# A change to a kernel

A Trainium2 kernel in raw Bass. Each change is traced through the code before it is run; then its result is given, and at the end why.

## The inputs

From the reference program:

~~~python
kernel_name = 'mk_conv_preact_d4_conv_nhwc128_r2_ac10bd'
~~~

The reference program's inputs, by name, type and shape:

~~~text
x: float32 [1, 192, 192, 64]
L0_conv_norm_w: float32 [64]
L0_conv_norm_b: float32 [64]
L0_conv_left_w: float32 [64, 64]
L0_conv_left_b: float32 [64]
L0_conv_right_w: float32 [64, 64]
L0_conv_right_b: float32 [64]
L0_conv_lgate_w: float32 [64, 64]
L0_conv_lgate_b: float32 [64]
L0_conv_rgate_w: float32 [64, 64]
L0_conv_rgate_b: float32 [64]
L0_conv_ogate_w: float32 [64, 64]
L0_conv_ogate_b: float32 [64]
L0_conv_ton_w: float32 [64]
L0_conv_ton_b: float32 [64]
L0_conv_out_w: float32 [64, 64]
L0_conv_out_b: float32 [64]
L1_conv_ln1_g: float32 [64]
L1_conv_ln1_b: float32 [64]
L1_conv_W_proj: float32 [64, 256]
L1_conv_W_gate: float32 [64, 64]
L1_conv_ln2_g: float32 [64]
L1_conv_ln2_b: float32 [64]
L1_conv_W_ab: float32 [64, 64]
L2_conv_ln_w: float32 [64]
L2_conv_ln_b: float32 [64]
L2_conv_w1: float32 [512, 64]
L2_conv_w2: float32 [64, 256]
L3_conv_mask: float32 [1, 192, 192]
L3_conv_norm_g: float32 [64]
L3_conv_norm_b: float32 [64]
L3_conv_norm_out_g: float32 [64]
L3_conv_norm_out_b: float32 [64]
L3_conv_Wa: float32 [64, 64]
L3_conv_ba: float32 [64]
L3_conv_Wb: float32 [64, 64]
L3_conv_bb: float32 [64]
L3_conv_Wga: float32 [64, 64]
L3_conv_bga: float32 [64]
L3_conv_Wgb: float32 [64, 64]
L3_conv_bgb: float32 [64]
L3_conv_Wo: float32 [64, 64]
L3_conv_bo: float32 [64]
L3_conv_Wgo: float32 [64, 64]
L3_conv_bgo: float32 [64]
~~~

## The kernel

This version passes the check below. Parts that the changes do not touch are left out, as marked.

~~~python
from contextlib import ExitStack
import numpy as np
import concourse.bass as bass
from concourse import mybir
F32 = mybir.dt.float32
BF16 = mybir.dt.bfloat16
ALU = mybir.AluOpType
ACT = mybir.ActivationFunctionType
AX = mybir.AxisListType
P = 128
N = 192
C = 64
U = 8
ROW = U * C
TILES = N * N // (P * U)
# ... lines 16 to 24 left out
PAIRS = U // 2
# ... lines 26 to 33 left out
HID = 256
FP8_MAX = 448.0
# ... lines 36 to 40 left out
RING = 4
# ... lines 42 to 45 left out
def pipeline(eng, stages, n=TILES, t0=0):
    leads = [stage[0] for stage in stages]
    turn = RING if any(len(stage) > 2 for stage in stages) else 2
    first, start, end = t0 - max(leads), t0 + 2 - min(leads), t0 + n - min(leads)
    turns = 0
    def step(i, buffer, which):
        for lead, f, *ring in stages:
            if which(lead):
                t, m = i(lead), buffer + lead
                f(t, m % 2, m % RING) if ring else f(t, m % 2)
    def peeled(i):
        step(lambda lead: i + lead, i, lambda lead: t0 <= i + lead < t0 + n)
    for i in range(first, start):
        peeled(i)
    if turns:
        with eng.Fori(start, start + turn * (turns - 1) + 1, turn) as i:
            for j in range(turn):
                step(lambda lead: i + (j + lead), start + j, lambda lead: True)
    for i in range(start + turn * turns, end):
        peeled(i)
def wait_free(eng, semaphore, value):
    if not (isinstance(value, int) and value <= 0):
        eng.wait_ge(semaphore, value)
def build(nc, x_in, weights, biases, norms, mask, mlp_norm, w1, w2, out, layers=4):
    with ExitStack() as ctx:
        def sb(name, shape, dt=F32):
            return ctx.enter_context(nc.sbuf_tensor(name, shape, dt))
        def sem(name):
            return ctx.enter_context(nc.semaphore(name))
# ... lines 75 to 78 left out
        work = sb("work", [P, 11264])
        def part(buf, lo, n, bufs=2):
            return buf[:, lo:lo + n * bufs].rearrange("p (b f) -> p b f", b=bufs)
        xin, _, _, xn, xnT = (part(work, 1024 * k, ROW) for k in range(5))
        normed = part(work, 1024, ROW, RING)
        sig = part(work, 6144, U * 3 * C)
        wbias = work[:, 9216:9216 + 3 * (PROJ + C)].rearrange("p (q e) -> p q e", q=3)
        wpair = work[:, 10368:10368 + 2 * (PROJ + C)]
        b_rows = work[:, 0:B_SLOTS * BLK * N].rearrange("p (b s k n) -> p b s k n", b=B_SLOTS, s=2, k=BLK // 2)
        xres, gate = part(work, 0, ROW, RING), part(work, 8192, ROW, RING)
        xn_out = part(work, 2048, ROW, RING)
        xnew, shifted, squares = (part(work, 5120 + 1024 * k, ROW) for k in range(3))
        acc = work[:, 6144:6144 + ROW]
        x_all = pairs[:].rearrange("p a c n -> p (a c n)")[:, 0:TILES * ROW].rearrange("p (t f) -> p t f", t=TILES)
        wide = pairs[:].rearrange("p a c n -> p (a c n)")
        h_norm, h_pre, h_act, h_scaled, h_added = (part(wide, 1024 * k, ROW) for k in range(5))
        h_magic = part(wide, 5120, ROW // 2).bitcast(BF16)
        q_in = part(wide, 6144, ROW // 2).bitcast(BF16)
        hidden = part(wide, 0, U * HID, RING)
# ... lines 98 to 106 stand in the diff
        fold_tmp = wide[:, 24576:24576 + PROJ + C]
        ident = sb("ident", [P, P])
        ident16 = sb("ident16", [P, P], BF16)
        ones = sb("ones", [P, P])
        half_power = sb("half_power", [P, U])
        wfold = sb("wfold", [P, 3, PROJ + C])
        nrm = sb("nrm", [P, 3, 4])
        nrm_d = sb("nrm_d", [P, 3, 2])
        mlp_wb = sb("mlp_wb", [P, 2, C])
        mask_sb = sb("mask_sb", [P, COLS])
        mask_t = sb("mask_t", [P, 2, U])
        stats = sb("stats", [P, 2, PAIRS, 6])
        ln_s = sb("ln_s", [P, 2, 3, U])
# ... lines 120 to 125 stand in the diff
        anchor = sb("anchor", [P, C])
        gn_mean = sb("gn_mean", [P, C])
        gn_rstd = sb("gn_rstd", [P, C])
        gn_s = sb("gn_s", [P, 8, GROUPS])
        gn_roots = sb("gn_roots", [P, GROUPS])
        w1s = sb("w1s", [P, 3, 2 * HID], BF16)
        w2s = sb("w2s", [P, 3, 2 * C], BF16)
# ... lines 133 to 143 stand in the diff
         ln_step,
         shift_step,
         var_ready,
         rstd_ready,
# ... lines 148 to 155 left out
         gate_stored,
# ... lines 157 to 163 left out
         xnew_stored,
         shift_ready,
         sq_ready,
         sums_ready,
         input_acc, input_summed,
         gn_step, gn_var, gn_pow,
         gn_picked, gn_spread, gn_ready,
# ... lines 171 to 182 stand in the diff
        res_loaded = [res_loaded] + [sem(f"sem_res_{k}") for k in range(1, RING)]
        x_whole = [sem(f"sem_whole_{k}") for k in range(len(WHOLE))]
        tri_before = {l: sum(k in TRIANGLES for k in range(l)) for l in range(5)}
        def x_base(l):
            return TILES * l
        def sum_base(l):
            return TILES * (l + 1)
# ... lines 190 to 218 left out
        def _(sp):
            def load_natural(dst, t, free0, signal):
                sp.dma_start(tokens(dst)[0:64], free0[0]).then_inc(signal, 16)
                sp.dma_start(tokens(dst)[64:P], free0[1]).then_inc(signal, 16)
# ... lines 223 to 253 left out
            sp.dma_start(x_all[:, 0, :], x_in[0]).then_inc(x_whole[0], 16)
            sp.dma_start(wfold[:], weights).then_inc(s_params, 16)
            sp.dma_start(nrm[:], norms).then_inc(s_params, 16)
            sp.dma_start(wbias, biases.partition_broadcast(P)).then_inc(s_params, 16)
            sp.dma_start(mlp_wb[:], mlp_norm.partition_broadcast(P)).then_inc(s_params, 16)
            sp.dma_start(mask_sb[:], mask).then_inc(s_params, 16)
            sp.wait_ge(s_const, 1)
            sp.dma_start(wq_raw[:, 0:512], w1).then_inc(s_params, 16)
            sp.dma_start(wq_raw[0:C, 512:768], w2).then_inc(s_params, 16)
            for k, (lo, hi) in enumerate(WHOLE[1:]):
                sp.dma_start(x_all[:, lo:hi, :], x_in[lo:hi].rearrange("t p f -> p t f")).then_inc(x_whole[k + 1], 16)
            def load_x(l, t, b, part_b):
                wait_free(sp, x_centred, x_base(l) + t - 1)
                for dst, src in rows_of(xin[:, b, :], x_source(l, t, part_b)):
                    sp.dma_start(dst, src).then_inc(x_loaded[b], 16)
            def load_residual(l, q, t, r, part_b):
                wait_free(sp, xnew_ready, x_base(l) + t - 3)
                for dst, src in rows_of(xres[:, r, :], x_source(l, t, part_b)):
                    sp.dma_start(dst, src).then_inc(res_loaded[r], 16)
                sp.dma_start(gate[:, r, :], gate_dram[TILES * q + t]).then_inc(res_loaded[r], 16)
            def load_residual_mlp(l, t, b):
# ... lines 275 to 280 stand in the diff
                    sp.dma_start(dst, src).then_inc(xnew_stored[b], 16)
            for l in range(layers):
                if l:
                    for b in range(2):
                        sp.wait_ge(xnew_stored[b], all_landed(X_STORES, l))
                if l in TRIANGLES:
                    q = TRIANGLES[l]
                    def input_stages(part_b, t0):
                        return [(0, lambda t, b: load_x(l, t + t0, b, part_b))]
                    by_part(input_stages, l == 1)
                    sp.wait_ge(pair_stored, 2 * TILES * (q + 1))
                    for k in range(BLOCKS):
                        if k >= B_SLOTS:
                            sp.wait_ge(chan_done, CHANNEL_PAIRS * (BLOCKS * q + k - B_SLOTS + 1))
                        load_b_rows(sp, k, 0)
                    sp.wait_ge(chan_done, CHANNEL_PAIRS * BLOCKS * (q + 1))
                    for b in range(2):
                        sp.wait_ge(gate_stored[b], 8 * TILES * (q + 1))
                    def output_stages(part_b, t0):
                        return [(3, lambda t, b, r: load_residual(l, q, t + t0, r, part_b), RING),
# ... lines 301 to 309 stand in the diff
        @block.gpsimd
        def _(pool):
            pool.memset(wq_raw[:, 512:768], 0.0).then_inc(s_const, 1)
            pool.memset(ident[:], 0.0).then_inc(s_const, 1)
            pool.memset(ident16[:], 0.0).then_inc(s_const, 1)
# ... lines 315 to 318 left out
            for m in (ident, ident16):
                pool.affine_select(out=m[:], in_=m[:], compare_op=ALU.not_equal, fill=1.0, base=0,
                                   pattern=[[-1, P]], channel_multiplier=1).then_inc(s_const, 1)
            def shift(src, r, b):
                wait_free(pool, sums_ready, r - 1)
                pool.tensor_tensor(tokens(shifted[:, b, :]), tokens(src), over_tokens(anchor[:]), ALU.subtract)\
# ... lines 325 to 335 left out
            def centre(l, t, b, r):
                if isinstance(t, int) and t < FIRST:
                    return
                pool.wait_ge(x_loaded[b], tile_landed(X_LOADS, l, t, b))
# ... lines 340 to 345 left out
            def scale(l, t, b, r):
                pool.wait_ge(x_centred, x_base(l) + t + 1)
                if isinstance(t, int) and t == 0:
                    pool.wait_ge(gn_ready, l + 1)
                pool.tensor_tensor(tokens(normed[:, r, :]), tokens(normed[:, r, :]), over_tokens(gn_rstd[:]), ALU.mult)\
                    .then_inc(x_scaled, 1)
# ... lines 352 to 358 left out
            def update_mlp(l, t, b):
                pool.wait_ge(prod_ready, x_base(l) + t + 1)
                wait_free(pool, xnew_stored[b], tile_landed(X_STORES, l, t - 2, b))
                pool.tensor_tensor(xnew[:, b, :], prod_m[:, b, :], xres_m[:, b, :], ALU.add).then_inc(xnew_ready, 1)
# ... lines 363 to 385 left out
        def _(dve):
            dve.wait_ge(anchor_sum, 1)
            dve.tensor_reduce(gn_s[:, 7, :], ps[:, 0, :].rearrange("p (u g e) -> p g u e", u=U, e=2), AX.XY, ALU.add)\
                .then_inc(anchor_step, 1)
            dve.wait_ge(anchor_step, 1)
            dve.tensor_scalar(anchor[:].rearrange("p (g e) -> p g e", e=2),
                              gn_s[:, 7, :].unsqueeze(2).to_broadcast([P, GROUPS, 2]),
                              1.0 / (P * U * 2), None, ALU.mult).then_inc(anchor_ready, 1)
            dve.wait_ge(s_params, 16 * 7)
            dve.tensor_scalar(mlp_wb[:, 0, :], mlp_wb[:, 0, :], ROOT_C, None, ALU.mult)
            def chain(ins, n):
                ins.then_inc(s_quant, 1)
                dve.wait_ge(s_quant, n)
            w1_rows = lambda ap: ap[:, 0:512].rearrange("p (k c) -> p k c", k=4)
            chain(dve.tensor_reduce(wscale[:, 0, 0:4], w1_rows(wq_raw)[:, :, 0:C], AX.X, ALU.max,
                                    apply_absolute_value=True), 1)
            chain(dve.tensor_reduce(wscale[:, 0, 4:5], wq_raw[:, 512:768], AX.X, ALU.max,
# ... lines 403 to 418 stand in the diff
                dve.wait_ge(s_fold, step)
                dve.tensor_scalar(fold_tmp[:, 0:PROJ], wfold[:, q, 0:PROJ], nrm_d[:, q, 0:1], None, ALU.mult)
                dve.tensor_scalar(fold_tmp[:, PROJ:], wfold[:, q, PROJ:], nrm_d[:, q, 1:2], None, ALU.mult).then_inc(s_fold, 1)
                dve.tensor_scalar(wfold[:, q, 0:PROJ], wfold[:, q, 0:PROJ], nrm[:, q, 0:1], ROOT_C, ALU.mult, ALU.mult)
                dve.tensor_scalar(wfold[:, q, PROJ:], wfold[:, q, PROJ:], nrm[:, q, 2:3], ROOT_C, ALU.mult, ALU.mult).then_inc(s_fold, 1)
                dve.wait_ge(s_fold_pe, q + 1)
                dve.tensor_tensor(fold_tmp, ps[:, 1, 0:PROJ + C], wbias[:, q, :], ALU.add).then_inc(s_fold, 1)
                dve.wait_ge(s_fold, step + 3)
                dve.scalar_tensor_tensor(out=wfold[:, q, :], in0=fold_tmp, scalar=ROOT_C / C, in1=wfold[:, q, :],
                                         op0=ALU.mult, op1=ALU.add).then_inc(s_fold, 1)
            dve.wait_ge(s_quant_pe, 1)
            n = 9
            for bank, dst, width in ((2, w1s, 2 * HID), (3, w2s, 2 * C)):
                rest = w_rest[:, 0:width]
                n += 5
                chain(dve.tensor_copy(dst[:, 0, :], ps[:, bank, 0:width]), n - 4)
                chain(dve.tensor_tensor(rest, ps[:, bank, 0:width], dst[:, 0, :], ALU.subtract), n - 3)
# ... lines 436 to 442 stand in the diff
                    dve.tensor_tensor(acc, x_all[:, 0, :], x_all[:, 1, :], ALU.add).then_inc(input_acc, 1)
                else:
                    dve.wait_ge(input_acc, t - 1)
                    dve.tensor_tensor(acc, acc, whole_tile(t), ALU.add).then_inc(input_acc, 1)
            pipeline(dve, [(0, accumulate)], TILES - 1, 1)
            def group_norm(l):
# ... lines 449 to 452 left out
                dve.wait_ge(sums_ready, sum_base(l))
                if l == 0:
                    dve.wait_ge(input_summed, 1)
                dve.tensor_reduce(gn_s[:, 0, :], ps[:, SUM, :].rearrange("p (u g e) -> p g u e", u=U, e=2), AX.XY, ALU.add)
                step(dve.tensor_reduce(gn_s[:, 1, :], ps[:, SQ, :].rearrange("p (u g e) -> p g u e", u=U, e=2), AX.XY, ALU.add), 1)
                step(dve.tensor_scalar(gn_s[:, 2, :], gn_s[:, 0, :], 1.0 / GN_COUNT, None, ALU.mult), 2)
                step(dve.tensor_tensor(gn_s[:, 3, :], gn_s[:, 2, :], gn_s[:, 2, :], ALU.mult), 3)
                step(dve.scalar_tensor_tensor(out=gn_s[:, 4, :], in0=gn_s[:, 1, :], scalar=1.0 / GN_COUNT, in1=gn_s[:, 3, :],
                                              op0=ALU.mult, op1=ALU.subtract), 4)
# ... lines 462 to 475 left out
                dve.tensor_copy(gn_rstd[:].rearrange("p (g e) -> p g e", e=2),
                                ps[:, 0, 0:GROUPS].unsqueeze(2).to_broadcast([P, GROUPS, 2])).then_inc(gn_ready, 1)
            def centre(l, t, b, r):
                dve.wait_ge(x_loaded[b], tile_landed(X_LOADS, l, t, b))
# ... lines 480 to 493 left out
            def pair_weights(q):
# ... lines 495 to 498 left out
                for h in range(2):
                    rows = slice(C * h, C * h + C)
# ... lines 501 to 511 left out
            def ln_var(l, side, t, b):
                dve.wait_ge(ln_step, ln_base(l, side) + t + 1)
                dve.tensor_scalar(small(b, VAR), of_stats(b, 2), C * LN_EPS, None, ALU.add).then_inc(var_ready, 1)
            def ln_shift(l, side, t, b):
# ... lines 516 to 518 left out
                dve.scalar_tensor_tensor(out=small(b, SHIFT), in0=of_stats(b, 1), scalar=-1.0, in1=small(b, RSTD),
                                         op0=ALU.mult, op1=ALU.mult).then_inc(shift_step, 1)
            def normalise(l, side, dst, t, b, r):
                n = ln_base(l, side) + t
                src = ln_source(side, t, r)
                dve.wait_ge(shift_step, n + 1)
                if l in TRIANGLES:
                    wait_free(dve, xnT_psum, tr_base(l, side) + t + 1 - dst.shape[1])
# ... lines 527 to 536 left out
            def store_pairs(l, half, t, b):
                q = TRIANGLES[l]
                k = 2 * (TILES * q + t) + half
                dst = pairs[:].rearrange("p s c n -> p (s c) n")
# ... lines 541 to 558 left out
            def move_products(q, k):
                for j in range(1, CHANNEL_PAIRS, 2):
                    dve.wait_ge(chan_done, CHANNEL_PAIRS * (BLOCKS * q + k) + j + 1)
                    dve.tensor_copy(pairs[:, 0, k * BLK + 2 * j:k * BLK + 2 * j + 2, :], ps[:, 2 * j:2 * j + 2, 0:COLS]).then_inc(z_dve, 1)
            def gated(l, t, b, r):
                q = TRIANGLES[l]
                dve.wait_ge(out_ready, TILES * q + t + 1)
                dve.wait_ge(res_loaded[r], tile_landed(RES_LOADS, l, t, r, RING))
                dve.tensor_tensor(gate[:, r, :], ps[:, b, :], gate[:, r, :], ALU.mult).then_inc(prod_ready, 1)
            def update(l, t, b, r):
                dve.wait_ge(prod_ready, x_base(l) + t + 1)
                wait_free(dve, xnew_stored[b], tile_landed(X_STORES, l, t - 2, b))
                if l != LAST:
                    wait_free(dve, shift_ready, sum_base(l) + t - 1)
                dve.tensor_tensor(xnew[:, b, :], gate[:, r, :], xres[:, r, :], ALU.add).then_inc(xnew_ready, 1)
# ... lines 574 to 579 left out
            def h_amax(t, b):
                dve.wait_ge(h_ready, t + 1)
                dve.tensor_reduce(tok[:, 0, :], tokens(h_act[:, b, :]), AX.X, ALU.max, apply_absolute_value=True)\
                    .then_inc(h_step, 1)
            def h_scale(t, b):
                dve.wait_ge(h_step, 3 * t + 1)
                dve.tensor_scalar(tok[:, 1, :], tok[:, 0, :], 1e-12, 1.0 / FP8_MAX, ALU.max, ALU.mult).then_inc(h_step, 1)
            def h_inverse(t, b):
                dve.wait_ge(h_step, 3 * t + 2)
                dve.tensor_copy(tile_row(sx_all, t), tok[:, 1, :])
                dve.reciprocal(tok[:, 2, :], tok[:, 1, :]).then_inc(h_step, 1)
            def h_rescale(t, b):
                dve.wait_ge(h_step, 3 * t + 3)
                dve.tensor_tensor(tokens(h_scaled[:, b, :]), tokens(h_act[:, b, :]), over_channels(tok[:, 2, :]), ALU.mult)\
                    .then_inc(hs_ready, 1)
            def h_add(t, b):
                dve.wait_ge(habs_ready, t + 1)
                dve.scalar_tensor_tensor(out=h_added[:, b, :], in0=h_magic[:, b, :], scalar=SUBNORMAL, in1=h_scaled[:, b, :],
# ... lines 598 to 637 stand in the diff
                dve.scalar_tensor_tensor(out=scaled[:, b, part_], in0=magic[:, b, part_], scalar=SUBNORMAL, in1=scaled[:, b, part_],
                                         op0=ALU.max, op1=ALU.add).then_inc(hid_added, 1)
            def hidden_round(half, t, b):
# ... lines 641 to 647 stand in the diff
                dve.wait_ge(mlp_out_ready, t + 1)
                wait_free(dve, xnew_ready, x_base(l) + t - 1)
                dve.wait_ge(mres_loaded[b], landed(16, t, b))
                dve.tensor_tensor(tokens(prod_m[:, b, :]), tokens(ps[:, O_BANK, :]),
                                  sg_all[:, bass.ds(t, 1), :].rearrange("p o u -> p (o u)").unsqueeze(2).to_broadcast([P, U, C]),
                                  ALU.mult).then_inc(prod_ready, 1)
            for l in range(layers):
                group_norm(l)
                dve.wait_ge(gn_ready, l + 1)
                if l in TRIANGLES:
                    q = TRIANGLES[l]
                    pair_weights(q)
                    pipeline(dve, layer_norm(l, 0, xn, 2, [(0, lambda t, b: store_pairs(l, 0, t, b)),
# ... lines 661 to 666 left out
                    pipeline(dve, layer_norm(l, 1, xn_out, 3, [(0, lambda t, b, r: gated(l, t, b, r), RING),
                                                                (0, lambda t, b, r: update(l, t, b, r), RING)]))
                else:
                    pipeline(dve, layer_norm(l, 0, h_norm, 2, [(0, h_amax), (0, h_scale)]) + [
                                   (1, h_weight),
                                   (0, h_inverse),
                                   (-1, h_add),
# ... lines 674 to 686 stand in the diff
            def square(r, b):
                act.wait_ge(shift_ready, r + 1)
                wait_free(act, sums_ready, r - 1)
                act.activation(squares[:, b, :], shifted[:, b, :], ACT.Square).then_inc(sq_ready, 1)
            def apart():
                act.sem_inc(s_apart, 1)
            def square_input(t, b):
                act.wait_ge(shift_ready, t + 1)
                wait_free(act, sums_ready, t - 1)
                apart()
                act.activation(squares[:, b, :], whole_tile(t), ACT.Square).then_inc(sq_ready, 1)
            for k, (lo, hi) in enumerate(SUM_PARTS):
                pipeline(act, [(0, square_input)], hi - lo, lo)
                if k == 0:
                    act.wait_ge(s_quant, 5)
                    act.activation(wq_magic, wq_y, ACT.Abs, scale=SPLIT).then_inc(s_quant_abs, 1)
            def evacuate_xnT(m, t, b, free_sem, free_value):
                act.wait_ge(xnT_psum, m + 1)
                if not (isinstance(t, int) and t < 2):
                    wait_free(act, free_sem, free_value)
                act.activation(xnT[:, b, :], ps[:, T_BANK + b, :], ACT.Copy, bias=1.0 / ROOT_C).then_inc(xnT_ready, 1)
            def normalise(l, side, dst, dst_used, t, b, r):
# ... lines 709 to 713 left out
                for u in range(DVE_TOKENS[l, side], U):
                    if side == 0:
                        src = normed[:, r, u * C:(u + 1) * C]
                    else:
                        src = pairs[:, 0, :, bass.ds(t * U + u, 1)].rearrange("p c o -> p (c o)")
                    last = act.activation(dst[:, r % dst.shape[1], u * C:(u + 1) * C], src, ACT.Identity,
                                          scale=ln_s[:, b, RSTD, u:u + 1], bias=ln_s[:, b, SHIFT, u:u + 1])
                last.then_inc(xn_act, 1)
            def gates(q, half, t, b):
                n = TILES * q + t
                if half == 0:
                    wait_free(act, gate_stored[b], landed(16, n - 2, b))
# ... lines 726 to 728 left out
                act.activation(sig[:, b, :].rearrange("p (k g) -> p k g", k=PAIRS)[:, 2 * half:2 * half + 2, :],
                               ps[:, bank:bank + 2, 0:GATES], ACT.Sigmoid).then_inc(sig_ready, 1)
            def store_gate(q, t, b):
                act.wait_ge(sig_ready, 2 * (TILES * q + t + 1))
                act.dma_start(tokens(gate_dram[TILES * q + t]),
                             sig[:, b, :].rearrange("p (u g) -> p u g", u=U)[:, :, 2 * C:3 * C]).then_inc(gate_stored[b], 16)
            def move_products(q, k):
                for j in range(0, CHANNEL_PAIRS, 2):
                    act.wait_ge(chan_done, CHANNEL_PAIRS * (BLOCKS * q + k) + j + 1)
                    apart()
                    act.activation(pairs[:, 0, k * BLK + 2 * j:k * BLK + 2 * j + 2, :], ps[:, 2 * j:2 * j + 2, 0:COLS], ACT.Copy)\
                        .then_inc(z_act, 1)
            def h_abs(t, b):
# ... lines 742 to 752 stand in the diff
                wait_free(act, acc_used, k - 1)
                bank = 2 * (pp % 2)
                act.activation(relu_a[:, pp % 2, :].rearrange("p (u f) -> p u f", f=HID),
# ... lines 756 to 778 stand in the diff
                    xn_transposed = lambda side: lambda t: wait_free(act, xnT_psum, tr_base(l, side) + t - (1, 3)[side])
                    pipeline(act, [(0, lambda t, b: gates(q, 0, t, b)),
                                   (1, lambda t, b: evacuate_xnT(tr_base(l, 0) + t, t, b, proj_ready, 2 * (TILES * q + t - 1))),
                                   (0, lambda t, b: gates(q, 1, t, b)),
                                   (2, lambda t, b, r: normalise(l, 0, xn, xn_transposed(0), t, b, r), RING),
# ... lines 784 to 792 left out
                    tail = [] if l == LAST else [(-1, lambda t, b: square(sum_base(l) + t, b))]
                    act.wait_ge(z_dve, CHANNEL_PAIRS // 2 * BLOCKS * (q + 1))
                    act.wait_ge(z_act, CHANNEL_PAIRS // 2 * BLOCKS * (q + 1))
                    pipeline(act, [(1, lambda t, b: evacuate_xnT(tr_base(l, 1) + t, t, b, out_ready, TILES * q + t - 1)),
# ... lines 797 to 811 stand in the diff
            pe.wait_ge(x_whole[0], 16)
            pe.matmul(ps[:, 0, :], ones[:], x_all[:, 0, :], start=True, stop=True).then_inc(anchor_sum, 1)
            def add_to_sums(t, r, b, which=(SUM, SQ)):
                pe.wait_ge(sq_ready, r + 1)
                first = isinstance(t, int) and t == 0
                end = isinstance(t, int) and t == TILES - 1
                for bank in which:
                    src = shifted if bank == SUM else squares
                    last = pe.matmul(ps[:, bank, :], ones[:], src[:, b, :], start=first, stop=end, skip_group_check=True)
                if SQ in which:
                    last.then_inc(sums_ready, 1)
            for k, (lo, hi) in enumerate(SUM_PARTS):
                pipeline(pe, [(0, lambda t, b: add_to_sums(t, t, b, (SQ,)))], hi - lo, lo)
                if 1 <= k <= 3:
                    pe.wait_ge(s_fold, 4 * (k - 1) + 2)
                    pe.matmul(ps[:, 1, 0:PROJ + C], ones[0:C, :], fold_tmp[0:C, :], start=True, stop=True).then_inc(s_fold_pe, 1)
                if k == 3:
                    pe.wait_ge(s_quant, 9)
                    for j in range(4):
                        pe.transpose(ps[:, 2, j * P:(j + 1) * P], wq_y[:, j * P:(j + 1) * P], ident[:])
                    for j in range(2):
                        last = pe.transpose(ps[:, 3, j * C:(j + 1) * C], wq_y[0:C, 512 + j * P:512 + (j + 1) * P], ident[0:C, 0:C])
                    last.then_inc(s_quant_pe, 1)
# ... lines 835 to 841 stand in the diff
                pe.wait_ge(xn_ready, ln_base(l, side) + t + 1)
                pe.wait_ge(xn_act, ln_base(l, side) + t + 1)
                wait_free(pe, xnT_ready, m - 1)
                for k in range(PAIRS):
                    last = pe.transpose(ps[:, T_BANK + b, k * P:(k + 1) * P], src[:, k * P:(k + 1) * P], ident[:])
                last.then_inc(xnT_psum, 1)
            def project(l, half, t, b):
# ... lines 849 to 852 left out
                for k in range(2):
                    last = pe.matmul(ps[:, GATE_BANK[half] + k, 0:GATES], xnT[:, b, (2 * half + k) * P:(2 * half + k + 1) * P],
# ... lines 855 to 857 left out
                for k in range(2):
                    last = pe.matmul(ps[:, half, k * VALUES:(k + 1) * VALUES], xnT[:, b, (2 * half + k) * P:(2 * half + k + 1) * P],
                                     wpair[:, 0:VALUES], start=True, stop=True)
                last.then_inc(proj_ready, 1)
            def multiply(q, k):
# ... lines 863 to 871 left out
                def half_rows(c):
                    rows = slice(64 * (c % 2), 64 * (c % 2) + 64)
# ... lines 874 to 895 left out
                def rest_last_rows():
                    for pair in range(0, BLK, 2):
                        for h in range(2):
                            for c in (pair, pair + 1):
                                stat, mov = half_rows(c)
                                pe.matmul(ps[64 * h:64 * h + 64, c, N:COLS], stat[:, P:N], mov[:, 96 * h:96 * h + 96],
                                          start=False, stop=False, skip_group_check=True)
# ... lines 903 to 915 left out
            def project_out(l, t, b):
                q = TRIANGLES[l]
                pe.wait_ge(xnT_ready, tr_base(l, 1) + t + 1)
                wait_free(pe, prod_ready, x_base(l) + t - 1)
                for k in range(PAIRS):
# ... lines 921 to 962 stand in the diff
                    last.then_inc(mlp_out_ready, 1)
            for l in range(layers):
                pe.wait_ge(gn_picked, l + 1)
                pe.matmul(ps[:, 0, 0:GROUPS], ones[:], gn_roots[:], start=True, stop=True).then_inc(gn_spread, 1)
                if l in TRIANGLES:
                    q = TRIANGLES[l]
                    pe.wait_ge(w_step, q + 2)
                    pipeline(pe, [(0, lambda t, b: project(l, 0, t, b)),
                                  (1, lambda t, b, r: transpose_xn(l, 0, t, b, r), RING),
                                  (0, lambda t, b: project(l, 1, t, b))])
                    for k in range(BLOCKS):
                        multiply(q, k)
                    tail = [] if l == LAST else [(-2, lambda t, b: add_to_sums(t, sum_base(l) + t, b))]
# ... lines 976 to 988 stand in the diff
    part_b = a[:, P:].reshape(2, TILES - TILES_A, U, N - P, *rest)
    part_b = np.moveaxis(part_b, (0, 3), (1, 2)).reshape(TILES - TILES_A, P, U, *rest)
    return np.ascontiguousarray(np.concatenate([part_a, part_b]))
# ... lines 992 to 1028 left out
~~~

## The check

Each version is built for the chip and then run in the instruction-level simulator with its race detector on. The run must end, and the outputs must be finite and agree with the reference within bounds. A version can fail by a data race, a semaphore race, a deadlock, NaN or inf, wrong values, a read of memory that it has not written, or a refusal by the build. The simulator fills memory that was never written with NaN and refuses most reads of bytes that still belong to an earlier tile.

## Change 1, to the kernel above

~~~diff
--- before.py
+++ after.py
@@ -98,9 +98,9 @@
         scaled = part(wide, 8192, U * HID)
         magic = part(wide, 12288, U * HID // 2).bitcast(BF16)
         relu_a = part(wide, 16384, 2 * HID)
-        q_all = wide[:, 17408:17408 + TILES * ROW].bitcast(BF16).rearrange("p (t f) -> p t f", t=TILES)
+        q_all = wide[:, 17408:17408 + TILES * ROW // 2].bitcast(BF16).rearrange("p (t k n) -> p t k n", t=TILES, k=PAIRS)
         q_hid = part(work, 0, U * HID // 2).bitcast(BF16)
-        q_hidT = part(work, 2048, U * HID // 2).bitcast(BF16)
+        q_hidT = part(work, 2048, U * HID // 2).bitcast(BF16).rearrange("p b (k n) -> p b k n", n=P)
         xres_m, prod_m = part(work, 8192, ROW), part(wide, 17408 + TILES * ROW, ROW)
         wq_raw, wq_y, wq_magic, wq_added, wq_q = (wide[:, TILES * ROW + 768 * k:TILES * ROW + 768 * (k + 1)] for k in range(5))
         w_rest = wide[:, TILES * ROW + 768 * 5:TILES * ROW + 768 * 5 + 640]
@@ -120,6 +120,7 @@
         VAR, RSTD, SHIFT = range(3)
         tok = sb("tok", [P, 8, U])
         sx_all = sb("sx_all", [P, TILES, U])
+        sx2_all = sb("sx2_all", [P, TILES, U])
         sg_all = sb("sg_all", [P, TILES, U])
         rescale = sb("rescale", [P, 2, U])
         wscale = sb("wscale", [P, 3, 5])
@@ -133,11 +134,11 @@
         ps = ctx.enter_context(nc.psum_tensor("ps", [P, 8, 512], F32))
         T_BANK, SUM, SQ = 4, 6, 7
         GATE_BANK = (2, 6)
-        H_BANK, O_BANK = 4, 5
+        O_BANK = 5
         (s_const,
          s_params,
          s_fold, s_fold_pe,
-         s_quant, s_quant_abs, s_quant_pe,
+         s_quant, s_quant_abs, s_quant_pe, s_wscale,
          x_loaded,
          x_centred,
          x_scaled,
@@ -171,12 +172,12 @@
          anchor_sum, anchor_step, anchor_ready,
          hw_ready, h_ready, h_step,
          hs_ready, habs_ready, hadd_ready, hq_ready,
-         qT_psum, qT_ready,
+         qT_ready, sx2_ready,
          acc_ready, relu_ready, acc_used,
          hid_step, hid_scaled, hid_abs, hid_added, hid_q,
-         hqT_psum, hqT_ready,
+         hqT_ready,
          mlp_out_ready, mres_loaded,
-         s_apart, s_pe_apart) = [sem(f"sem_{k}") for k in range(70)]
+         s_apart) = [sem(f"sem_{k}") for k in range(69)]
         x_loaded, gate_stored, xnew_stored, mres_loaded = [
             (one, sem(f"sem_odd_{k}")) for k, one in enumerate((x_loaded, gate_stored, xnew_stored, mres_loaded))]
         b_staged = [sem(f"sem_b_rows_{k}") for k in range(B_SLOTS)]
@@ -275,6 +276,13 @@
                 wait_free(sp, xnew_ready, x_base(l) + t - 1)
                 for dst, src in rows_of(xres_m[:, b, :], x_source(l, t, False)):
                     sp.dma_start(dst, src).then_inc(mres_loaded[b], 16)
+            def transpose_q(t, b):
+                sp.wait_ge(hq_ready, t + 1)
+                sp.dma_start_transpose(q_all[:, t, :, :], q_in[:, b, :]).then_inc(qT_ready, 16)
+            def transpose_hidden(t, b):
+                sp.wait_ge(hid_q, 2 * (t + 1))
+                wait_free(sp, mlp_out_ready, t - 1)
+                sp.dma_start_transpose(q_hidT[:, b, :, :], q_hid[:, b, :]).then_inc(hqT_ready, 16)
             def store_x(l, t, b, part_b):
                 sp.wait_ge(xnew_ready, x_base(l) + t + 1)
                 for src, dst in rows_of(xnew[:, b, :], x_target(l, t, part_b)):
@@ -301,9 +309,11 @@
                                 (0, lambda t, b: store_x(l, t + t0, b, part_b))]
                     by_part(output_stages, l < 2)
                 else:
-                    pipeline(sp, [(0, lambda t, b: load_x(l, t, b, False))])
-                    pipeline(sp, [(1, lambda t, b: load_residual_mlp(l, t, b)),
-                                  (0, lambda t, b: store_x(l, t, b, False))])
+                    pipeline(sp, [(6, lambda t, b: load_x(l, t, b, False)),
+                                  (-1, transpose_q)])
+                    pipeline(sp, [(-5, lambda t, b: load_residual_mlp(l, t, b)),
+                                  (-6, lambda t, b: store_x(l, t, b, False)),
+                                  (-3, transpose_hidden)])
             for b in range(2):
                 sp.wait_ge(xnew_stored[b], all_landed(X_STORES, layers))
                 sp.wait_ge(gate_stored[b], 8 * TILES * tri_before[layers])
@@ -403,16 +413,19 @@
                                     apply_absolute_value=True), 2)
             chain(dve.tensor_scalar(wscale[:, 1, :], wscale[:, 0, :], 1e-12, 1.0 / FP8_MAX, ALU.max, ALU.mult), 3)
             chain(dve.reciprocal(wscale[:, 2, :], wscale[:, 1, :]), 4)
-            def by_row_scale(dst, src, k):
-                for j in range(4):
-                    dve.tensor_scalar(dst[:, j * P:(j + 1) * P], src[:, j * P:(j + 1) * P], wscale[:, k, j:j + 1], None, ALU.mult)
-                return dve.tensor_scalar(dst[:, 512:768], src[:, 512:768], wscale[:, k, 4:5], None, ALU.mult)
-            chain(by_row_scale(wq_y, wq_raw, 2), 5)
+            for j in range(4):
+                dve.tensor_scalar(wq_y[:, j * P:(j + 1) * P], wq_raw[:, j * P:(j + 1) * P], wscale[:, 2, j:j + 1], None, ALU.mult)
+            chain(dve.tensor_scalar(wq_y[:, 512:768], wq_raw[:, 512:768], wscale[:, 2, 4:5], None, ALU.mult), 5)
             dve.wait_ge(s_quant_abs, 1)
             chain(dve.tensor_scalar(wq_magic, wq_magic, SUBNORMAL, None, ALU.max), 6)
             chain(dve.tensor_tensor(wq_added, wq_magic, wq_y, ALU.add), 7)
             chain(dve.tensor_tensor(wq_q, wq_magic, wq_added, ALU.subtract), 8)
-            chain(by_row_scale(wq_y, wq_q, 1), 9)
+            dve.tensor_tensor(wscale[:, 1, 0:2], wscale[:, 1, 0:2], wscale[:, 1, 2:4], ALU.mult).then_inc(s_wscale, 1)
+            dve.wait_ge(s_wscale, 1)
+            for j in range(2):
+                dve.tensor_scalar(wq_y[:, j * P:(j + 1) * P], wq_q[:, j * P:(j + 1) * P], wscale[:, 1, j:j + 1], None, ALU.mult)
+            dve.tensor_copy(wq_y[:, 2 * P:4 * P], wq_q[:, 2 * P:4 * P])
+            chain(dve.tensor_scalar(wq_y[:, 512:768], wq_q[:, 512:768], wscale[:, 1, 4:5], None, ALU.mult), 9)
             dve.tensor_tensor(nrm_d[:], nrm[:, :, 1:4:2], nrm[:, :, 0:3:2], ALU.subtract).then_inc(s_fold, 1)
             for q in range(3):
                 step = 4 * q + 1
@@ -436,7 +449,6 @@
                 chain(dve.tensor_copy(dst[:, 1, :], rest), n - 2)
                 chain(dve.tensor_tensor(rest, rest, dst[:, 1, :], ALU.subtract), n - 1)
                 chain(dve.tensor_copy(dst[:, 2, :], rest), n)
-            dve.tensor_copy(w1s[C:P, 0, :], w1s[C:P, 1, :]).then_inc(s_quant, 1)
             def accumulate(t, b):
                 dve.wait_ge(shift_ready, t + 1)
                 if isinstance(t, int) and t == 1:
@@ -598,40 +610,38 @@
                                          op0=ALU.max, op1=ALU.add).then_inc(hadd_ready, 1)
             def h_round(t, b):
                 dve.wait_ge(hadd_ready, t + 1)
-                wait_free(dve, qT_psum, t - 1)
+                wait_free(dve, qT_ready, 16 * (t - 1))
                 dve.scalar_tensor_tensor(out=q_in[:, b, :], in0=h_magic[:, b, :], scalar=SUBNORMAL, in1=h_added[:, b, :],
                                          op0=ALU.max, op1=ALU.subtract).then_inc(hq_ready, 1)
             def hidden_rows(r):
                 return hidden[:, r, :].rearrange("p (u f) -> p u f", f=HID)
             def hidden_product(pp, t, b, r):
                 if pp == 0:
-                    wait_free(dve, hid_scaled, t - 3)
+                    wait_free(dve, hid_scaled, 2 * (t - 3))
                 dve.wait_ge(relu_ready, PAIRS * t + pp + 1)
                 bank = 2 * (pp % 2)
                 dve.tensor_tensor(hidden_rows(r)[:, 2 * pp:2 * pp + 2, :], ps[:, bank:bank + 2, HID:2 * HID],
                                   relu_a[:, pp % 2, :].rearrange("p (u f) -> p u f", f=HID), ALU.mult).then_inc(acc_used, 1)
             def tile_row(ap, t):
                 return ap[:, bass.ds(t, 1), :].rearrange("p o u -> p (o u)")
-            def square_sx(t, b):
-                wait_free(dve, hid_step, 6 * t)
-                dve.tensor_tensor(tok[:, 4, :], tile_row(sx_all, t), tile_row(sx_all, t), ALU.mult).then_inc(hid_step, 1)
             def hidden_amax(t, b, r):
                 dve.wait_ge(acc_used, PAIRS * (t + 1))
                 dve.tensor_reduce(tok[:, 3, :], hidden_rows(r), AX.X, ALU.max, apply_absolute_value=True).then_inc(hid_step, 1)
             def amax_of_product(t, b):
-                dve.wait_ge(hid_step, 6 * t + 2)
-                dve.tensor_tensor(tok[:, 5, :], tok[:, 3, :], tok[:, 4, :], ALU.mult).then_inc(hid_step, 1)
+                if t == 0:
+                    dve.wait_ge(sx2_ready, 1)
+                dve.wait_ge(hid_step, 5 * t + 1)
+                dve.tensor_tensor(tok[:, 5, :], tok[:, 3, :], sx2_all[:, t, :], ALU.mult).then_inc(hid_step, 1)
             def hidden_row_scale(t, b):
-                dve.wait_ge(hid_step, 6 * t + 3)
-                dve.tensor_scalar(tok[:, 6, :], tok[:, 5, :], 1e-12, 1.0 / FP8_MAX, ALU.max, ALU.mult).then_inc(hid_step, 1)
+                dve.wait_ge(hid_step, 5 * t + 2)
+                dve.tensor_scalar(sg_all[:, t, :], tok[:, 5, :], 1e-12, 1.0 / FP8_MAX, ALU.max, ALU.mult).then_inc(hid_step, 1)
             def hidden_inverse(t, b):
-                dve.wait_ge(hid_step, 6 * t + 4)
-                dve.tensor_copy(tile_row(sg_all, t), tok[:, 6, :])
-                dve.reciprocal(tok[:, 7, :], tok[:, 6, :]).then_inc(hid_step, 1)
+                dve.wait_ge(hid_step, 5 * t + 3)
+                dve.reciprocal(tok[:, 7, :], sg_all[:, t, :]).then_inc(hid_step, 1)
             def hidden_rescale(t, b):
-                dve.wait_ge(hid_step, 6 * t + 5)
-                wait_free(dve, hid_scaled, t - 1)
-                dve.tensor_tensor(rescale[:, b, :], tok[:, 7, :], tok[:, 4, :], ALU.mult).then_inc(hid_step, 1)
+                dve.wait_ge(hid_step, 5 * t + 4)
+                wait_free(dve, hid_scaled, 2 * (t - 1))
+                dve.tensor_tensor(rescale[:, b, :], tok[:, 7, :], sx2_all[:, t, :], ALU.mult).then_inc(hid_step, 1)
             def hidden_add(half, t, b):
                 part_ = slice(half * HALF * HID, (half + 1) * HALF * HID)
                 dve.wait_ge(hid_abs, 2 * t + half + 1)
@@ -641,7 +651,7 @@
                 part_ = slice(half * HALF * HID, (half + 1) * HALF * HID)
                 dve.wait_ge(hid_added, 2 * t + half + 1)
                 if half == 0:
-                    wait_free(dve, hqT_psum, 2 * (t - 1))
+                    wait_free(dve, hqT_ready, 16 * (t - 1))
                 dve.scalar_tensor_tensor(out=q_hid[:, b, part_], in0=magic[:, b, part_], scalar=SUBNORMAL, in1=scaled[:, b, part_],
                                          op0=ALU.max, op1=ALU.subtract).then_inc(hid_q, 1)
             def mlp_update(l, t, b):
@@ -674,13 +684,13 @@
                                    (0, h_rescale),
                                    (-1, h_round),
                                    (5, lambda t, b, r: centre(l, t, b, r), RING)])
-                    dve.wait_ge(qT_ready, TILES)
+                    dve.wait_ge(qT_ready, 16 * TILES)
                     pair = lambda pp: (0, lambda t, b, r: hidden_product(pp, t, b, r), RING)
                     round_ = lambda half: (-3, lambda t, b: hidden_round(half, t, b))
                     add = lambda half: (-3, lambda t, b: hidden_add(half, t, b))
                     pipeline(dve, [pair(0), (-6, lambda t, b: mlp_update(l, t, b)),
-                                   pair(1), (-1, square_sx), (-1, hidden_amax, RING), add(0), (-1, amax_of_product),
-                                   pair(2), round_(0), (-1, hidden_row_scale), add(1), (-1, hidden_inverse),
+                                   add(0), pair(1), (-1, hidden_amax, RING),
+                                   pair(2), (-1, amax_of_product), round_(0), (-1, hidden_row_scale), add(1), (-1, hidden_inverse),
                                    pair(3), (-1, hidden_rescale), round_(1)])
         @block.scalar
         def _(act):
@@ -742,11 +752,6 @@
                 act.wait_ge(hs_ready, t + 1)
                 wait_free(act, hq_ready, t - 1)
                 act.activation(h_magic[:, b, :], h_scaled[:, b, :], ACT.Abs, scale=SPLIT).then_inc(habs_ready, 1)
-            def evacuate_qT(t, b):
-                act.wait_ge(qT_psum, t + 1)
-                apart()
-                act.activation(q_all[:, bass.ds(t, 1), :].rearrange("p o f -> p (o f)"),
-                               ps[:, T_BANK + b, :].bitcast(BF16), ACT.Copy).then_inc(qT_ready, 1)
             def relu(pp, t, b):
                 k = PAIRS * t + pp
                 act.wait_ge(acc_ready, k + 1)
@@ -756,23 +761,16 @@
                                ps[:, bank:bank + 2, 0:HID], ACT.Relu).then_inc(relu_ready, 1)
             def hidden_scale(half, t, b, r):
                 if half == 0:
-                    act.wait_ge(hid_step, 6 * (t + 1))
+                    act.wait_ge(hid_step, 5 * (t + 1))
                     wait_free(act, hid_q, 2 * (t - 1))
                 for u in range(HALF * half, HALF * half + HALF):
                     last = act.activation(scaled[:, b, u * HID:(u + 1) * HID], hidden[:, r, u * HID:(u + 1) * HID],
                                           ACT.Copy, scale=rescale[:, b, u:u + 1])
-                if half:
-                    last.then_inc(hid_scaled, 1)
+                last.then_inc(hid_scaled, 1)
             def hidden_abs(half, t, b):
                 part_ = slice(half * HALF * HID, (half + 1) * HALF * HID)
-                act.wait_ge(hid_scaled, t + 1)
+                act.wait_ge(hid_scaled, 2 * t + half + 1)
                 act.activation(magic[:, b, part_], scaled[:, b, part_], ACT.Abs, scale=SPLIT).then_inc(hid_abs, 1)
-            def evacuate_hqT(half, t, b):
-                act.wait_ge(hqT_psum, 2 * t + half + 1)
-                if half == 0:
-                    wait_free(act, mlp_out_ready, t - 1)
-                act.activation(q_hidT[:, b, half * 1024:(half + 1) * 1024], ps[:, H_BANK, :].bitcast(BF16), ACT.Copy)\
-                    .then_inc(hqT_ready, 1)
             for l in range(layers):
                 if l in TRIANGLES:
                     q = TRIANGLES[l]
@@ -797,15 +795,16 @@
                                    (3, lambda t, b, r: normalise(l, 1, xn_out, xn_transposed(1), t, b, r), RING)] + tail)
                 else:
                     pipeline(act, [(2, lambda t, b, r: normalise(l, 0, h_norm, lambda t: wait_free(act, hw_ready, t - 1), t, b, r), RING),
-                                   (0, h_abs), (-2, evacuate_qT)])
+                                   (0, h_abs)])
+                    act.wait_ge(h_step, 3 * TILES)
+                    act.activation(sx2_all[:], sx_all[:], ACT.Square).then_inc(sx2_ready, 1)
                     pair = lambda pp: (0, lambda t, b: relu(pp, t, b))
                     scale = lambda half: (-2, lambda t, b, r: hidden_scale(half, t, b, r), RING)
                     absolute = lambda half: (-2, lambda t, b: hidden_abs(half, t, b))
-                    evacuate = lambda half: (-4, lambda t, b: evacuate_hqT(half, t, b))
                     pipeline(act, [pair(0), scale(0),
-                                   pair(1), scale(1),
-                                   pair(2), evacuate(0), absolute(0), (-6, lambda t, b: square(sum_base(l) + t, b)),
-                                   pair(3), evacuate(1), absolute(1)])
+                                   pair(1), absolute(0),
+                                   pair(2), scale(1),
+                                   pair(3), absolute(1), (-6, lambda t, b: square(sum_base(l) + t, b))])
         @block.tensor
         def _(pe):
             pe.wait_ge(s_const, 8)
@@ -835,7 +834,7 @@
             pe.wait_ge(input_acc, TILES - 1)
             pe.matmul(ps[:, SUM, :], ones[:], acc, start=True, stop=True, skip_group_check=True).then_inc(input_summed, 1)
             pe.wait_ge(s_fold, 13)
-            pe.wait_ge(s_quant, 20)
+            pe.wait_ge(s_quant, 19)
             def transpose_xn(l, side, t, b, r):
                 m = tr_base(l, side) + t
                 src = xn_out[:, r, :] if side else xn[:, b, :]
@@ -921,42 +920,25 @@
                     last = pe.matmul(ps[:, b, k * P:(k + 1) * P], xnT[:, b, k * P:(k + 1) * P],
                                      wpair[:, 2 * PROJ:], start=True, stop=True)
                 last.then_inc(out_ready, 1)
-            def transpose_q(t, b):
-                pe.wait_ge(hq_ready, t + 1)
-                wait_free(pe, qT_ready, t - 1)
-                pe.sem_inc(s_pe_apart, 1)
-                for u in range(U):
-                    for copy in range(2):
-                        last = pe.transpose(ps[copy * C:copy * C + C, T_BANK + b, :].bitcast(BF16)[:, u * P:(u + 1) * P],
-                                            q_in[:, b, u * C:(u + 1) * C], ident16[:])
-                last.then_inc(qT_psum, 1)
             def hidden_layer(pp, t, b):
-                if isinstance(t, int) and t == 0 and pp == 0:
-                    pe.wait_ge(qT_ready, TILES)
+                if t == 0 and pp == 0:
+                    pe.wait_ge(qT_ready, 16 * TILES)
                 k = PAIRS * t + pp
                 wait_free(pe, acc_used, k - 1)
-                for h in range(2):
-                    out_ab = ps[:, 2 * (pp % 2) + h, :]
-                    u = 2 * pp + h
-                    q_token = q_all[:, bass.ds(t, 1), u * P:(u + 1) * P].rearrange("p o n -> p (o n)")
-                    pe.matmul(out_ab, q_token, w1s[:, 0, :], start=True, stop=False)
-                    last = pe.matmul(out_ab, q_token[0:C], w1s[0:C, 2, :], start=False, stop=True)
+                for part_, width in enumerate((2 * HID, HID, HID)):
+                    for h in range(2):
+                        rows = slice(C * h, C * h + C)
+                        last = pe.matmul(ps[:, 2 * (pp % 2) + h, 0:width], q_all[rows, t, pp, :], w1s[rows, part_, 0:width],
+                                         start=part_ == 0, stop=part_ == 2, skip_group_check=True)
                 last.then_inc(acc_ready, 1)
-            def transpose_hidden(half, t, b):
-                pe.wait_ge(hid_q, 2 * t + half + 1)
-                wait_free(pe, hqT_ready, 2 * t + half)
-                for k in range(8):
-                    last = pe.transpose(ps[:, H_BANK, :].bitcast(BF16)[:, k * P:(k + 1) * P],
-                                        q_hid[:, b, (8 * half + k) * P:(8 * half + k + 1) * P], ident16[:])
-                last.then_inc(hqT_psum, 1)
             def mlp_out(l, half, t, b):
                 if half == 0:
-                    pe.wait_ge(hqT_ready, 2 * (t + 1))
+                    pe.wait_ge(hqT_ready, 16 * (t + 1))
                     wait_free(pe, prod_ready, x_base(l) + t)
                 for u in range(HALF * half, HALF * half + HALF):
                     for part_ in range(3):
                         for chunk in range(2):
-                            last = pe.matmul(ps[:, O_BANK, u * C:(u + 1) * C], q_hidT[:, b, (2 * u + chunk) * P:(2 * u + chunk + 1) * P],
+                            last = pe.matmul(ps[:, O_BANK, u * C:(u + 1) * C], q_hidT[:, b, 2 * u + chunk, :],
                                              w2s[:, part_, chunk * C:(chunk + 1) * C],
                                              start=(part_ == 0 and chunk == 0), stop=(part_ == 2 and chunk == 1))
                 if half:
@@ -976,13 +958,11 @@
                     pipeline(pe, [(0, lambda t, b: project_out(l, t, b)),
                                   (1, lambda t, b, r: transpose_xn(l, 1, t, b, r), RING)] + tail)
                 else:
-                    pipeline(pe, [(-1, transpose_q)])
                     pair = lambda pp: (0, lambda t, b: hidden_layer(pp, t, b))
-                    turn = lambda half: (-4, lambda t, b: transpose_hidden(half, t, b))
                     out_half = lambda half: (-5, lambda t, b: mlp_out(l, half, t, b))
                     sums = lambda bank: (-7, lambda t, b: add_to_sums(t, sum_base(l) + t, b, (bank,)))
-                    pipeline(pe, [pair(0), pair(1), sums(SUM), turn(0), out_half(0),
-                                  pair(2), sums(SQ), pair(3), turn(1), out_half(1)])
+                    pipeline(pe, [pair(0), sums(SUM), pair(1), out_half(0),
+                                  pair(2), sums(SQ), pair(3), out_half(1)])
 def tiles_of(a):
     rest = a.shape[2:]
     part_a = a[:, :P].reshape(TILES_A, U, P, *rest).swapaxes(1, 2)
~~~

### Trace

1. Hunks, in order.
- q_all halves to `TILES * ROW // 2` words and gains axes k,n. q_hidT gains k,n.
- sx2_all is new.
- H_BANK, qT_psum, hqT_psum and s_pe_apart go. s_wscale and sx2_ready come.
- SP gains transpose_q and transpose_hidden, with new leads.
- The DVE weight scaling changes (wscale, wq_y), and the last w1s copy goes.
- h_round and hidden_round wait on DMA counts. hid_step goes from 6 to 5 per tile, and hid_scaled from 1 to 2.
- ACT loses its two evacuations, adds the sx2 square and reorders its stages.
- PE loses both transposes, hidden_layer takes half-row operands, and mlp_out indexes by chunk.

2. Sizes. TILES = 192*192/1024 = 36 and ROW = 512. q_all is 36*256 = 9216 words = 18432 bf16 = 36*4*128. q_hidT has 2048 bf16 per buffer = 16*128. The transpose sources are q_in [128, 512] and q_hid [128, 2048], so the 4 and 16 blocks of 128x128 fit. The data are 2-byte, the destination is SBUF and the issuer is SP, as the Trainium skill's DMA page requires. The semaphore list loses three names and gains two: 70 to 69. This closes.

3. Weights. Are rows 64 to 127 of w1s valid with the removed copy? `w1_rows(wq_raw)[:, :, 0:C]` takes the scale from half of each 128-column block, and the old kernel used rows C:P as another copy of the same weights. After the transpose, both row halves therefore hold w1. Now w1s[:, 1] and [:, 2] keep their residuals in both halves.
Columns HID: skip the residuals. Blocks 2 and 3 are now unscaled rounded values, which fit the first bf16 term. Their scale is moved into blocks 0 and 1 by `wscale[:, 1, 0:2] * wscale[:, 1, 2:4]`. Relu of a positively scaled value is that value scaled, so the product is unchanged. The s_wscale wait orders this write before its use as a scalar. chain reaches 9 and then 9+10 = 19, and PE waits 19. Values close.

4. hidden_layer. For pp = 0, h = 0 uses rows 0-63 into bank 0, and h = 1 uses rows 64-127 into bank 1. At pp = 1 the banks are 2 and 3. Two row tiles never write one bank, so the collision of different row tiles does not arise. Part 0 has start over 512 columns, and parts 1 and 2 add onto columns 0:256. The two groups are in separate banks. acc_used k-1 frees banks at pp-2. This closes.

5. hid_step. The increments per tile are amax, product, row scale, inverse, rescale: five. The waits are 5t+1 to 5t+4, and ACT waits 5(t+1). For t = 0: 1, 2, 3, 4, 5; for t = 35: 176 to 179, then 180. sg_all is written directly, and later waits cover it before mlp_update. sx2_all is written after `h_step >= 108`, which follows the last sx_all copy, and DVE waits sx2_ready at t = 0. `t == 0` is a plain integer test because `turns = 0`.

6. hid_scaled. The product for t overwrites ring slot t-4 and waits 2(t-3), which covers tiles 0 to t-4. Rescale waits 2(t-1), covering t-2. hidden_abs waits 2t+half+1. These agree.

7. Deadlock. In phase one, SP step i runs load_x(i+6), which needs x_centred for about i+5 tiles, then transpose_q(i-1). The DVE lead of 5 places centre(i+4) in step i-1. h_round(i-1) on DVE step i needs transposes through i-3, which are in SP step i-2. No cycle.
In phase two, transpose_hidden(i-3) follows store_x(i-6). That store needs mlp_update(i-6) in DVE step i, which needs mlp_out(i-6) in PE step i-1, which needs transpose i-6 in SP step i-3. add(0) in DVE step i needs absolute(0, i-3) in ACT step i-1. No cycle closes here either.

8. DMA semaphores: can two transposes be in flight on one count? transpose_q(t) does `sp.wait_ge(hq_ready, t + 1)` and then issues with `.then_inc(qT_ready, 16)`. Nothing makes it wait for transpose t-1. h_round(t) waits `16 * (t - 1)`.
At t = 2 it waits 16, meaning transpose 0. By then h_round(1) may have raised hq_ready to 2, and its own wait was 0. SP may therefore have issued transpose 1 while transpose 0 is unfinished. The 16 can be met by a mix of both DMAs' increments. The Trainium skill states that completion is not FIFO per issuing engine, and that two DMAs in flight on one semaphore can satisfy a wait for the first early. Then h_round(2) overwrites q_in[:, 0], which transpose 0 may still be reading.

9. Does another line order them? hq_ready counts only DVE rounds. h_round(1) waits `16 * 0`, which wait_free skips. So none of the printed lines orders them at t = 1.

10. hqT_ready behaves alike. mlp_out(0) waits 16. transpose_hidden(1) waits hid_q 4 and mlp_out_ready 0, which is skipped, and hidden_round(0, 1) waits 0. Transposes 0 and 1 may both be outstanding when PE waits for 16, so q_hidT[:, 0] may be read incomplete. The waits for `16 * TILES` are full totals and are sound.

11. The contrast within the file: x_loaded, gate_stored, xnew_stored and mres_loaded are each a pair indexed by buffer, and res_loaded is a ring of four. Each of these keeps the DMAs of different buffers on separate counts. qT_ready and hqT_ready have no odd partner, so those lines do not protect them.

12. Forecast. Arithmetic, counts, banks and stage order hold. The weak point is a pair of shared DMA counts whose intermediate values can be met by different transposes, first at h_round with t = 2. The semaphore race stands ahead of the data race on q_in that follows from it. Residual doubt: the detector may take same-queue transposes as ordered.

Verdict before the run: it fails with a semaphore race (chance of passing: 34 in 100).

### Result

The version failed with a semaphore race.

~~~text
SemaphoreRace: DVE (I-7374) waits for semaphore $155 sem_55 >= 16, which can be met by SP (I-774) (incremented it to 16) and also by SP (I-778) (incremented it to 32): on hardware the wait may pass after either.
~~~

## Trying a fix

Step 8 found it: DVE's wait for sem_55 >= 16 is `h_round` at t = 2 on `qT_ready`; SP I-774 and I-778 are then transposes 0 and 1. Each buffer needs its own count. `hqT_ready`, named in step 10, needs the same split.

~~~diff
--- before.py
+++ after.py
@@ -179,6 +179,6 @@
          mlp_out_ready, mres_loaded,
          s_apart) = [sem(f"sem_{k}") for k in range(69)]
-        x_loaded, gate_stored, xnew_stored, mres_loaded = [
-            (one, sem(f"sem_odd_{k}")) for k, one in enumerate((x_loaded, gate_stored, xnew_stored, mres_loaded))]
+        x_loaded, gate_stored, xnew_stored, mres_loaded, qT_ready, hqT_ready = [
+            (one, sem(f"sem_odd_{k}")) for k, one in enumerate((x_loaded, gate_stored, xnew_stored, mres_loaded, qT_ready, hqT_ready))]
         b_staged = [sem(f"sem_b_rows_{k}") for k in range(B_SLOTS)]
         res_loaded = [res_loaded] + [sem(f"sem_res_{k}") for k in range(1, RING)]
@@ -279,9 +279,9 @@
             def transpose_q(t, b):
                 sp.wait_ge(hq_ready, t + 1)
-                sp.dma_start_transpose(q_all[:, t, :, :], q_in[:, b, :]).then_inc(qT_ready, 16)
+                sp.dma_start_transpose(q_all[:, t, :, :], q_in[:, b, :]).then_inc(qT_ready[b], 16)
             def transpose_hidden(t, b):
                 sp.wait_ge(hid_q, 2 * (t + 1))
                 wait_free(sp, mlp_out_ready, t - 1)
-                sp.dma_start_transpose(q_hidT[:, b, :, :], q_hid[:, b, :]).then_inc(hqT_ready, 16)
+                sp.dma_start_transpose(q_hidT[:, b, :, :], q_hid[:, b, :]).then_inc(hqT_ready[b], 16)
             def store_x(l, t, b, part_b):
                 sp.wait_ge(xnew_ready, x_base(l) + t + 1)
@@ -611,5 +611,5 @@
             def h_round(t, b):
                 dve.wait_ge(hadd_ready, t + 1)
-                wait_free(dve, qT_ready, 16 * (t - 1))
+                wait_free(dve, qT_ready[b], 16 * (t // 2))
                 dve.scalar_tensor_tensor(out=q_in[:, b, :], in0=h_magic[:, b, :], scalar=SUBNORMAL, in1=h_added[:, b, :],
                                          op0=ALU.max, op1=ALU.subtract).then_inc(hq_ready, 1)
@@ -652,5 +652,5 @@
                 dve.wait_ge(hid_added, 2 * t + half + 1)
                 if half == 0:
-                    wait_free(dve, hqT_ready, 16 * (t - 1))
+                    wait_free(dve, hqT_ready[b], 16 * (t // 2))
                 dve.scalar_tensor_tensor(out=q_hid[:, b, part_], in0=magic[:, b, part_], scalar=SUBNORMAL, in1=scaled[:, b, part_],
                                          op0=ALU.max, op1=ALU.subtract).then_inc(hid_q, 1)
@@ -685,5 +685,6 @@
                                    (-1, h_round),
                                    (5, lambda t, b, r: centre(l, t, b, r), RING)])
-                    dve.wait_ge(qT_ready, 16 * TILES)
+                    for b in range(2):
+                        dve.wait_ge(qT_ready[b], 16 * TILES // 2)
                     pair = lambda pp: (0, lambda t, b, r: hidden_product(pp, t, b, r), RING)
                     round_ = lambda half: (-3, lambda t, b: hidden_round(half, t, b))
@@ -923,5 +924,6 @@
             def hidden_layer(pp, t, b):
                 if t == 0 and pp == 0:
-                    pe.wait_ge(qT_ready, 16 * TILES)
+                    for k in range(2):
+                        pe.wait_ge(qT_ready[k], 16 * TILES // 2)
                 k = PAIRS * t + pp
                 wait_free(pe, acc_used, k - 1)
@@ -934,5 +936,5 @@
             def mlp_out(l, half, t, b):
                 if half == 0:
-                    pe.wait_ge(hqT_ready, 16 * (t + 1))
+                    pe.wait_ge(hqT_ready[b], 16 * (t // 2 + 1))
                     wait_free(pe, prod_ready, x_base(l) + t)
                 for u in range(HALF * half, HALF * half + HALF):
~~~

Transpose t + 2 shares its count only with transposes of its own buffer, and its issue follows the round that waited for transpose t. So `16 * (t // 2)` has one meaning, and PE's `16 * (t // 2 + 1)` counts through tile t. With 36 tiles each count ends at 288. Two semaphores are added. The risk lies in what the first race hid: the transposes' layout, the weight scaling or the left-out lines. Chance of passing: 77 in 100.

The patched version passed the check.

The pass confirms that one count per buffer removes the semaphore race and that the counts of 288 are reached; the patched version was not run on a chip. The patch cures the fault: each intermediate wait now has one set of transposes that can meet it. It gives up no part of the change and still lets transposes of both buffers be in flight. The split of `hqT_ready` was not tested alone, and the printed code shows no further place to mend.

## Why change 1 failed

The rule is in the Trainium skill's DMA page: a DMA's engines add to its semaphore as each finishes, so two DMAs in flight on one semaphore can satisfy a wait before the first has landed.

Before the change no DMA stood here. `h_round` waited on `qT_psum`, which PE raised by one per transposed tile, and matmuls and transposes complete in program order on PE, so every intermediate value had one meaning. By the skill page's partial-increment account a chip could be harmed too (not run).

The trace in hindsight. The forecast was right. Step 8 decided it, and step 9 showed that the wait of `h_round` at t = 1 is 0 and skipped; both hold.

Step 3 infers that both row halves of `w1s` hold w1 from the old copy line, since the host packing is left out. The patched version passes with that weight code unchanged, which supports the inference.

The result settles step 12's doubt: the checker does not take SP's transposes on one semaphore as ordered. Step 10's second fault, on `hqT_ready`, is not in the message. The patched version does not have it: it increments `hqT_ready[b]` and waits `16 * (t // 2 + 1)` in `mlp_out` and `16 * (t // 2)` in `hidden_round`.

To carry over. When several DMAs count on one semaphore, as here where DMAs replace an engine's transposes, take each wait for less than the full total. Check whether a DMA that it does not count can add to the semaphore without being ordered after the wait or after the increments that the wait counts. If so, give each in-flight buffer its own semaphore, or make the issuer wait for the earlier DMA before it issues the later one.
